# A change to a kernel

A Trainium2 kernel in raw Bass. Each change is traced through the code before it is run; then its result is given, and at the end why.

## The inputs

From the reference program:

~~~python
kernel_name = 'mk_gnn_ffn_d2_gnn_r16_1f936d'
~~~

The reference program's inputs, by name, type and shape:

~~~text
x: float32 [625, 512]
src: int32 [20000]
dst: int32 [20000]
L0_gnn_W_conv: float32 [512, 128]
L0_gnn_b_conv: float32 [128]
L0_gnn_W_lin: float32 [128, 512]
L0_gnn_b_lin: float32 [512]
L0_ffn_Wa: float32 [3, 160, 160]
L0_ffn_ba: float32 [3, 160]
L0_ffn_Ws: float32 [3, 160, 160]
L0_ffn_bs: float32 [3, 160]
L1_gnn_W: float32 [3, 512, 512]
L1_gnn_b: float32 [3, 512]
L1_ffn_Wr: float32 [15, 512]
L1_ffn_br: float32 [15]
L1_ffn_W1: float32 [16, 512, 2048]
L1_ffn_b1: float32 [16, 2048]
L1_ffn_W2: float32 [16, 2048, 512]
L1_ffn_b2: float32 [16, 512]
~~~

## The kernel

This version passes the check below. Parts that the changes do not touch are left out, as marked.

~~~python
from contextlib import ExitStack
import numpy as np
import concourse.bass as bass
from concourse import mybir
F32 = mybir.dt.float32
BF16 = mybir.dt.bfloat16
F16 = mybir.dt.float16
I32 = mybir.dt.int32
U32 = mybir.dt.uint32
ALU = mybir.AluOpType
ACT = mybir.ActivationFunctionType
AX = mybir.AxisListType
N_NODES, DIM, N_EDGES = 625, 512, 20000
NCH = 5
NC = N_NODES // NCH
KD = DIM // 128
HALF = (N_NODES + 1) // 2
NPAD = 2 * HALF
HALVES = ((0, HALF), (HALF, N_NODES))
EPS = 1e-5
RING = 4
GROUP = RING * NC
EG = N_EDGES // GROUP
DW = NC + 1
ACT_D = 2
GE = 160
GM, GT = 128, GE - 128
CASES = 4
NT = CASES + 1
NF = 5
RESULT = 100
NE, HID = 16, 2048
MH = HID // 128
SA, SB_ = 64, 32
SLOTS = SA + SB_
MORE = (N_NODES - 1) // SLOTS
MAX_PAIRS = NE // 2 + -(-MORE // 2)
TAB = 2 * MAX_PAIRS
ROUND = 12582912.0
def build(nc, x, src, dst, Wconv, bconv, Wlin, blin, Wa, ba, Ws, bs, Wg, bg, Wr, br, W1, b1, W2, b2, out):
    ctx = ExitStack()
    with ctx:
        ctx.enter_context(nc.allow_non_contiguous_dma(reason="small bias columns"))
        def sb(name, shape, dt=F32):
            return ctx.enter_context(nc.sbuf_tensor(name, shape, dt))
        def sem(name):
            return ctx.enter_context(nc.semaphore(name))
        w1_sb = [sb(f"w1_{b}", [128, KD, HID]) for b in range(2)]
        w2_sb = [sb(f"w2_{b}", [128, MH, DIM]) for b in range(2)]
        xs = sb("xs", [128, NCH, DIM])
        xn = sb("xn", [128, NCH, DIM])
        XT = sb("XT", [128, 4 * NPAD])
        H = sb("H", [128, NCH * DIM])
        FB = sb("FB", [128, 4 * NPAD])
        C = sb("C", [128, NCH, NPAD])
        G = sb("G", [128, KD * DIM])
# ... lines 57 to 62 left out
        iota = sb("iota", [128, NPAD], F16)
        rev = sb("rev", [128, NCH, 64], F16)
        stats = sb("stats", [128, NCH, 6])
        mv = sb("mv", [128, NCH, 2])
        rstd = sb("rstd", [128, NCH])
# ... lines 68 to 77 left out
        gidx = sb("gidx", [128, NCH], U32)
        ranges = sb("ranges", [1, 3, NCH], I32)
        tab = sb("tab", [1, TAB], I32)
        npairs_t = sb("npairs_t", [1, 1], I32)
# ... lines 82 to 84 left out
        P = ctx.enter_context(nc.psum_tensor("P", [128, 8, 512], F32))
        sqd = H[:, 1504:1504 + (ACT_D * DW + 1) // 2].bitcast(BF16)[:, 0:ACT_D * DW].rearrange("p (r n) -> p r n", r=ACT_D)
        assert RING * HALF + RING * DW // 2 <= 1504
        S = H[:, 0:RING * HALF].bitcast(BF16).rearrange("p (r n) -> p r n", r=RING)
        D = H[:, RING * HALF:RING * HALF + RING * DW // 2].bitcast(BF16).rearrange("p (r n) -> p r n", r=RING)
# ... lines 90 to 111 left out
        def ffn_features(layer, t):
            if t < CASES:
                return (FB if layer else XT)[:, t * N_NODES:(t + 1) * N_NODES]
            return H[:, layer * N_NODES:(layer + 1) * N_NODES]
        def ffn_group(g):
            layer, h, t = g // (2 * NT), g // NT % 2, g % NT
            return (layer, t) + HALVES[h]
        bg2_b = FB[:, 0:DIM]
        wr_nat = XT[0:15, 1280:1280 + DIM]
        h_sb = H[:, 0:3 * DIM].rearrange("p (t n) -> p t n", t=3)
        xT = [H[:, 1536 + b * KD * SLOTS:1536 + (b + 1) * KD * SLOTS].rearrange("p (k s) -> p k s", k=KD) for b in range(2)]
        hT = FB[:, 0:MH * SLOTS].rearrange("p (m s) -> p m s", m=MH)
        xr = [XT[0:SLOTS, b * DIM:(b + 1) * DIM] for b in range(2)]
        y_sb = [XT[:, 1024 + b * 384:1024 + (b + 1) * 384] for b in range(2)]
        b1_nat = G[:, 0:256].rearrange("p (h n) -> p h n", h=2)
        b1T = G[:, 256:512]
        bT = [G[:, 512 + b * MH:512 + (b + 1) * MH] for b in range(2)]
        b2g = C[0:NC, :, 0:DIM]
        x_dram = nc.dram_tensor("x_rows", [(TAB + 1) * SLOTS, DIM], F32, kind="Internal").ap()
        y_dram = nc.dram_tensor("y_rows", [TAB * SLOTS, DIM], F32, kind="Internal").ap()
        def sv(at, *dims):
            n = int(np.prod(dims))
            v = small[:, at:at + n]
            names = " ".join(f"d{i}" for i in range(len(dims)))
            if len(dims) > 1:
                v = v.rearrange(f"p ({names}) -> p {names}", **{f"d{i}": d for i, d in enumerate(dims)})
            return v
# ... lines 139 to 149 left out
        s_dve = sem("dve_chain")
        s_var, s_std, s_ln = sem("var_ready"), sem("std_ready"), sem("layernorm_ready")
# ... lines 152 to 156 left out
        s_blk, s_h0s = sem("block_counted"), sem("h0_scaled")
        s_sq, s_dis, s_disc, s_A = (sem(n) for n in ("sqrt_degree_ready", "dis_ready", "dis_col", "adjacency_ready"))
        s_dcp = sem("dis_col_product")
        s_agg0, s_agg0c, s_lin, s_x1 = sem("agg0_ready"), sem("agg0_copied"), sem("lin_ready"), sem("x1_ready")
        s_feat, s_fT, s_fTc, s_wmid, s_wmidc = (sem(n) for n in ("feat_ready", "featT", "featT_copied", "wmid_T", "wmid_copied"))
        s_fm, s_fd, s_fa, s_y3 = sem("ffn_mm"), sem("ffn_dve_copied"), sem("ffn_act_copied"), sem("ffn_out_ready")
        s_y3c, s_wint = sem("ffn_out_copied"), sem("win_tail_copied")
        s_xsum = sem("x1_plus_norm")
        s_gh, s_ghc, s_ga, s_gac, s_x3 = (sem(n) for n in ("gnn_h", "gnn_h_copied", "gnn_agg", "gnn_agg_copied", "x3_ready"))
        s_wrT, s_wrTc, s_lg, s_oh, s_rank, s_table = (sem(n) for n in ("wr_T", "wr_T_copied", "logits", "onehot16", "ranks", "table_ready"))
        s_scat, s_b2g, s_b1, s_b1T, s_b1Tc, s_x3b = (sem(n) for n in
            ("rows_scattered", "b2_gathered", "b1_in", "b1_transposed", "b1_copied", "x3_plus_b2"))
        s_xT, s_xTc = sem("tile_transposed"), sem("tile_copied")
        s_h, s_hc, s_hT, s_gelu, s_l2 = (sem(n) for n in ("hidden_bank", "hidden_copied", "hidden_transposed", "gelu_done", "expert_out"))
        s_bTc, s_ycp, s_w1u = sem("tile_bias_copied"), sem("y_copied"), sem("w1_rows_used")
        s_yst = [sem(f"y_stored{b}") for b in range(2)]
        s_gat, s_fin, s_out, s_stored = [sem(f"y_gathered{c}") for c in range(NCH)], sem("final_ready"), sem("out_stored"), sem("all_tiles_stored")
        block = ctx.enter_context(nc.Block())
        def rows16(n):
            return ((0, n // 16 * 16), (n // 16 * 16, n))
        n_zero, n_ffnw = [0], [0]
        @block.sync
        def _(sp):
            for i, e in enumerate((src, dst)):
                sp.dma_start(ei[:, i, :], e.rearrange("(g e) -> g e", e=GROUP)).then_inc(s_edges, 16)
            xv = x.rearrange("(c p) d -> p c d", p=NC)
            for a, b in rows16(NC):
                sp.dma_start(xs[a:b, :, :], xv[a:b]).then_inc(s_x, 16)
            sp.dma_start(wconv, Wconv.rearrange("(k p) n -> p k n", p=128)).then_inc(s_wconv, 16)
            sp.wait_ge(s_zero, 1)
            blk = SLOTS * NCH
            for rows, first in ((x_dram, 0), (y_dram, NE * SLOTS)):
                for at in range(first, rows.shape[0], blk):
                    k = min(blk, rows.shape[0] - at) // SLOTS
                    sp.dma_start(rows[at:at + k * SLOTS, :].rearrange("(p c) n -> p c n", p=SLOTS), xn[0:SLOTS, 0:k, :]).then_inc(s_yz, 16)
                    n_zero[0] += 16
            sp.dma_start(bconv_c[:, :], bconv.rearrange("(p a) -> p a", a=1)).then_inc(s_cols, 16)
            for l in range(2):
                sp.dma_start(bg_c[:, l, :], bg[l, :].rearrange("(k p) -> p k", p=128)).then_inc(s_cols, 16)
            sp.dma_start(br_b[0:NC, :], br.rearrange("(a n) -> a n", a=1).to_broadcast([NC, 15])).then_inc(s_cols, 16)
            for q, (w, b) in enumerate(((Wa, ba), (Ws, bs))):
                loads = [(wnat[:, q, :], w[1, 0:GM, 0:GM]),
# ... lines 199 to 229 left out
            sp.wait_ge(s_blk, NCH)
            sp.dma_start(blin_b[0:NC, :], blin.rearrange("(a n) -> a n", a=1).to_broadcast([NC, DIM])).then_inc(s_blin, 16)
            sp.wait_ge(s_h0, 2)
            sp.dma_start(wlin, Wlin).then_inc(s_wlin, 16)
            sp.wait_ge(s_y3, 3)
            for l in range(3):
# ... lines 236 to 238 left out
                if l == 0:
                    sp.dma_start(bg2_b[0:NC, :], bg[2:3, :].to_broadcast([NC, DIM])).then_inc(s_bg2, 16)
            sp.wait_ge(s_gh, NCH * 3)
            sp.dma_start(b1_nat, b1.rearrange("e (m p) -> (e m) p", p=128).rearrange("(h r) p -> r h p", h=2)).then_inc(s_b1, 16)
            def load_rows(b, i):
                sp.dma_start(xr[b], x_dram[bass.ds(i * SLOTS, SLOTS), :]).then_inc(s_xr[b], 16)
            sp.wait_ge(s_scat, 16 * NCH)
            load_rows(0, 0)
            load_rows(1, 1)
            sp.wait_ge(s_xT, 1)
            load_rows(0, 2)
            pairs = sp.value_load(npairs_t[0:1, 0:1], min_val=NE // 2, max_val=MAX_PAIRS)
            with sp.Fori(0, pairs - 1) as p:
                for b in range(2):
                    done = 2 * p + b + 1
                    e = sp.value_load(tab[0:1, bass.ds(done + 1, 1)], min_val=0, max_val=NE - 1)
                    for k in range(KD):
                        if k < KD - 1:
                            sp.wait_ge(s_w1u, (done - 1) * (KD - 1) + k + 1)
                        else:
                            sp.wait_ge(s_h, done * 3)
                        sp.dma_start(w1_sb[b][:, k, :], W1[bass.ds(e, 1), k * 128:(k + 1) * 128, :].rearrange("a p n -> (a p) n")).then_inc(s_w1[b], 16)
                    sp.wait_ge(s_xT, done + 1)
                    load_rows(1 - b, done + 2)
                    for q in range(4):
                        sp.wait_ge(s_l2, 4 * (done - 1) + q + 1)
                        sp.dma_start(w2_sb[b][:, 4 * q:4 * q + 4, :],
                                     W2[bass.ds(e, 1), q * DIM:(q + 1) * DIM, :].rearrange("a (m p) n -> p (a m) n", p=128)).then_inc(s_w2[b][q], 16)
            for c in range(NCH):
                sp.wait_ge(s_fin, c + 1)
                for i, (a, b) in enumerate(rows16(NC)):
                    sp.dma_start(out[c * NC + a:c * NC + b, :], xs[a:b, c, :]).then_inc(s_out, 16)
            sp.wait_ge(s_out, 16 * 2 * NCH)
        @block.gpsimd
        def _(pool):
            n = [0]
            def link(ins):
                n[0] += 1
                ins.then_inc(s_pool, 1)
                pool.wait_ge(s_pool, n[0])
            nc.gpsimd.iota(iota_i[:, :], pattern=[[1, NPAD]], base=0, channel_multiplier=0).then_inc(s_iota, 1)
            nc.gpsimd.iota(rev_i, pattern=[[0, NCH * 4], [-1, 16]], base=16, channel_multiplier=0).then_inc(s_rev, 1)
            nc.gpsimd.memset(wnat[:, 4, :], 0.0)
            nc.gpsimd.memset(w3_T[:, :, :], 0.0)
            nc.gpsimd.memset(xn[:, :, :], 0.0).then_inc(s_zero, 1)
            link(nc.gpsimd.memset(ident[:, :], 0.0))
            nc.gpsimd.affine_select(out=ident[:, :], in_=ident[:, :], compare_op=ALU.not_equal, fill=1.0, base=0,
                                    pattern=[[-1, 128]], channel_multiplier=1).then_inc(s_ident, 1)
            nc.gpsimd.iota(thr_i[:, :], pattern=[[SLOTS, 16]], base=SLOTS, channel_multiplier=0).then_inc(s_iota, 1)
            nc.gpsimd.memset(ones[:, :], 1.0).then_inc(s_ones, 1)
            link(nc.gpsimd.memset(ones16[:, :], 1.0))
            nc.gpsimd.affine_select(out=tri16[:, :], in_=ones16[:, :], compare_op=ALU.is_gt, fill=0.0, base=0,
                                    pattern=[[1, 128]], channel_multiplier=-1).then_inc(s_ones, 1)
            link(nc.gpsimd.memset(loops[:, :], 0.0))
            nc.gpsimd.affine_select(out=ident16, in_=ident16, compare_op=ALU.not_equal, fill=1.0, base=0,
                                    pattern=[[-1, NC]], channel_multiplier=1).then_inc(s_loops, 1)
            nc.gpsimd.memset(G[:, 1024:1024 + 4 * GE], 0.0).then_inc(s_winz, 1)
            pool.wait_ge(s_blin, 16)
            pool.wait_ge(s_ln, 1)
            nc.gpsimd.tensor_tensor(xs[0:NC, :, :], xs[0:NC, :, :],
                                    blin_b[0:NC, :].unsqueeze(1).to_broadcast([NC, NCH, DIM]), ALU.add).then_inc(s_xb, 1)
            pool.wait_ge(s_ln, 2)
            nc.gpsimd.tensor_tensor(xs[0:NC, :, :], xs[0:NC, :, :], xn[0:NC, :, :], ALU.add).then_inc(s_xsum, 1)
            pool.wait_ge(s_table, 1)
            for c in range(NCH):
                nc.gpsimd.indirect_dma_start(out=x_dram[:, :], out_offset=bass.IndirectOffsetOnAxis(ap=gidx[0:NC, c:c + 1], axis=0),
                                             in_=xn[0:NC, c, :], in_offset=None).then_inc(s_scat, 16)
            for c in range(NCH):
                nc.gpsimd.indirect_dma_start(out=b2g[:, c, :], out_offset=None, in_=b2,
                                             in_offset=bass.IndirectOffsetOnAxis(ap=lidx[0:NC, c:c + 1], axis=0)).then_inc(s_b2g, 16)
            pool.wait_ge(s_b2g, 16 * NCH)
            nc.gpsimd.tensor_tensor(xs[0:NC, :, :], xs[0:NC, :, :], b2g, ALU.add).then_inc(s_x3b, 1)
            pairs = pool.value_load(npairs_t[0:1, 0:1], min_val=NE // 2, max_val=MAX_PAIRS)
            for b in range(2):
                pool.wait_ge(s_yst[b], 96 * pairs + 96)
            pool.sem_inc(s_stored, 1)
            pool.wait_ge(s_stored, 1)
            for c in range(NCH):
                nc.gpsimd.indirect_dma_start(out=xn[0:NC, c, :], out_offset=None, in_=y_dram[:, :],
                                             in_offset=bass.IndirectOffsetOnAxis(ap=gidx[0:NC, c:c + 1], axis=0)).then_inc(s_gat[c], 16)
            for c in range(NCH):
                pool.wait_ge(s_gat[c], 16)
        @block.scalar
        def _(act):
            ln_no = [0]
            def sqrt_var():
                ln_no[0] += 1
                act.wait_ge(s_var, ln_no[0])
                nc.scalar.activation(rstd[0:NC, :], rstd[0:NC, :], ACT.Sqrt).then_inc(s_std, 1)
            tp_no = [0]
            def copy_chunk(c, bank):
                tp_no[0] += 1
                act.wait_ge(s_tp, tp_no[0])
                nc.scalar.activation(XTn[:, :, c * NC:(c + 1) * NC], P[:, bank, 0:KD * NC].rearrange("p (k n) -> p k n", k=KD),
                                     ACT.Copy).then_inc(s_tpc, 1)
            def copy_transposed():
                for c in range(NCH):
                    copy_chunk(c, c)
# ... lines 337 to 356 left out
            for t in range(NCH):
                if t < NCH - 1:
                    target_onehots(t + 1)
                act.wait_ge(s_blk, t + 1)
                nc.scalar.activation(dis_r[0:NC, t * NC:(t + 1) * NC], P[0:NC, 2 * (t % 3) + 1, NC:2 * NC], ACT.Sqrt).then_inc(s_sq, 1)
                if t == 0:
                    act.wait_ge(s_wmid, 1)
# ... lines 364 to 388 left out
            for l in range(2):
                for g in range(2 * KD):
                    m, (a, b) = g // 2, HALVES[g % 2]
                    act.wait_ge(s_ga, l * (2 * KD) + g + 1)
                    nc.scalar.activation(XTn[:, m, a:b], P[:, (5 + g) % 8, 0:b - a], ACT.Relu,
                                         bias=bg_c[:, l, m:m + 1]).then_inc(s_gac, 1)
            sqrt_var()
            copy_transposed()
            act.sem_inc(s_ycp, 1)
            for b in range(2):
                act.sem_inc(s_yst[b], 96)
            act.wait_ge(s_table, 1)
            pairs = act.value_load(npairs_t[0:1, 0:1], min_val=NE // 2, max_val=MAX_PAIRS)
            with act.Fori(0, pairs) as p:
                for b in range(2):
                    i = 2 * p + b
                    act.wait_ge(s_bTc, i + 1)
# ... lines 406 to 412 left out
                    act.wait_ge(s_hT, 3 * i + 3)
                    for m in range(MH):
                        g = nc.scalar.activation(hT[:, m, SA:SLOTS], P[:, 0, m * SB_:(m + 1) * SB_], ACT.Gelu, bias=bT[b][:, m:m + 1])
                        if m % 4 == 3:
                            g.then_inc(s_gelu, 1)
                    act.wait_ge(s_l2, 4 * i + 4)
                    act.wait_ge(s_yst[b], 96 * p + 96)
                    nc.scalar.activation(y_sb[b][:, 256:384], P[:, 5, 0:128], ACT.Copy)
                    nc.scalar.activation(y_sb[b][:, 0:256], P[:, 7, 0:256], ACT.Copy).then_inc(s_ycp, 1)
                    act.wait_ge(s_ycp, i + 2)
                    for g in range(2):
                        act.dma_start(y_dram[bass.ds(i * SLOTS, SA), g * 256:(g + 1) * 256], y_sb[b][g * SA:(g + 1) * SA, 0:256]).then_inc(s_yst[b], 16)
                    for g in range(4):
                        act.dma_start(y_dram[bass.ds(i * SLOTS + SA, SB_), g * 128:(g + 1) * 128], y_sb[b][g * SB_:(g + 1) * SB_, 256:384]).then_inc(s_yst[b], 16)
        @block.tensor
        def _(pe):
            pe.wait_ge(s_ident, 1)
            pe.wait_ge(s_er, 1)
            for i in range(2):
                for j in range(RING):
# ... lines 433 to 436 left out
            for i in range(2):
                mm = nc.tensor.matmul(P[0:1, 7, i * EG:(i + 1) * EG], stats[0:EG, 0, i:i + 1], ident[0:EG, 0:EG], start=True, stop=True)
            mm.then_inc(s_mmrow, 1)
            pe.wait_ge(s_ones, 2)
            pe.wait_ge(s_loops, 1)
            pe.wait_ge(s_range, 1)
            def count_block(t):
                b0 = 2 * (t % 3)
                odd = t % 2
                if t >= 3:
                    pe.wait_ge(s_A, t - 2)
                length = pe.value_load(ranges[0:1, 1, t:t + 1], min_val=1, max_val=EG)
                base = pe.value_load(ranges[0:1, 2, t:t + 1], min_val=0, max_val=NCH * EG)
                nc.tensor.matmul(P[0:NC, b0, 0:4 * NC], ident16, loops[0:NC, 0:4 * NC], start=True, stop=False, skip_group_check=True)
                nc.tensor.matmul(P[0:NC, b0 + 1, 0:2 * NC], ident16, loops[0:NC, 0:2 * NC], start=True, stop=False, skip_group_check=True)
                with pe.Fori(0, length) as u:
                    for j in range(RING):
                        pe.wait_ge(s_onehot, (base + u) * RING + j + 1)
                        if j < ACT_D:
                            pe.wait_ge(s_dhot, (base + u) * ACT_D + ACT_D + j + 1)
                        hot = D[0:NC, j, odd:odd + NC]
                        for m in range(NCH):
                            nc.tensor.matmul(P[0:NC, b0 + m // 4, (m % 4) * NC:(m % 4 + 1) * NC], S[0:NC, j, m * NC:(m + 1) * NC], hot,
                                             start=False, stop=False, skip_group_check=True)
                        nc.tensor.matmul(P[0:NC, b0 + 1, NC:2 * NC], ones16[0:NC, 0:NC], hot,
                                         start=False, stop=False, skip_group_check=True).then_inc(s_used, 1)
                nc.tensor.matmul(P[0:NC, b0 + 1, NC:2 * NC], ones16[0:NC, 0:NC], ident16, start=False, stop=False, skip_group_check=True)
                w = GROUP - t * NC
                nc.tensor.matmul(P[0:NC, b0, 0:4 * NC], ident16, loops[0:NC, w:w + 4 * NC], start=False, stop=True, skip_group_check=True)
                nc.tensor.matmul(P[0:NC, b0 + 1, 0:2 * NC], ident16, loops[0:NC, w + 4 * NC:w + 6 * NC],
                                 start=False, stop=True, skip_group_check=True).then_inc(s_blk, 1)
            def transpose_chunk(c, bank):
                for k in range(KD):
                    t = nc.tensor.transpose(P[:, bank, k * NC:(k + 1) * NC], xn[0:NC, c, k * 128:(k + 1) * 128], ident[0:NC, 0:NC])
                t.then_inc(s_tp, 1)
            def conv_chunk(c, bank, at):
                pe.wait_ge(s_tpc, c + 1)
                for k in range(KD):
                    mm = nc.tensor.matmul(P[0:NC, bank, at:at + 128], XTn[:, k, c * NC:(c + 1) * NC],
                                          wconv[:, k, :], start=(k == 0), stop=(k == KD - 1))
                if c >= 3:
                    mm.then_inc(s_h0, 1)
            count_block(0)
            pe.wait_ge(s_ffnw, n_ffnw[0])
# ... lines 481 to 483 left out
                nc.tensor.transpose(P[:, bank, at:at + 128], wnat[:, k, :], ident[:, :])
            for k in range(KD):
                t = nc.tensor.transpose(P[:, 7, k * 15:(k + 1) * 15], wr_nat[:, k * 128:(k + 1) * 128], ident[0:15, 0:15])
            t.then_inc(s_wmid, 1)
            count_block(1)
            pe.wait_ge(s_wmidc, 3)
            pe.wait_ge(s_ln, 1)
            pe.wait_ge(s_wconv, 16)
            transpose_chunk(0, 6)
            for t in range(2, NCH):
                count_block(t)
                conv_chunk(t - 2, 7, (t - 2) * 128)
                transpose_chunk(t - 1, 6)
            pe.wait_ge(s_A, 4)
            transpose_chunk(4, 0)
            conv_chunk(3, 7, 3 * 128)
            conv_chunk(4, 1, 0)
            ln_no = [1]
            def transpose_norm():
                ln_no[0] += 1
                pe.wait_ge(s_ln, ln_no[0])
                for c in range(NCH):
                    transpose_chunk(c, c)
            pe.wait_ge(s_dis, NCH)
            for c in range(NCH):
                mm = nc.tensor.matmul(P[0:NC, 5, 400 + c:401 + c], dis_r[0:1, c * NC:(c + 1) * NC], ones[0:1, 0:1], start=True, stop=True)
            mm.then_inc(s_dcp, 1)
            pe.wait_ge(s_h0s, 1)
            pe.wait_ge(s_A, NCH)
            for c in range(NCH):
                for i, (a, b) in enumerate(HALVES):
                    mm = nc.tensor.matmul(P[:, 2 + i, 0:b - a], h0[0:NC, c, :], C[0:NC, c, a:b], start=(c == 0), stop=(c == NCH - 1))
                    if c == NCH - 1:
                        mm.then_inc(s_agg0, 1)
            pe.wait_ge(s_agg0c, 2)
            pe.wait_ge(s_wlin, 16)
# ... lines 520 to 530 left out
            for g in range(4 * NT):
# ... lines 532 to 546 left out
                else:
                    nc.tensor.matmul(bank, wmid[:, 4, :], ffn_features(0, CASES)[:, a:b], start=True, stop=False, skip_group_check=True)
                    for c in range(CASES):
                        mm = nc.tensor.matmul(P[c * GT:(c + 1) * GT, g % 8, 0:b - a], wmid[:, 3, c * GT:(c + 1) * GT],
                                              ffn_features(0, c)[:, a:b], start=False, stop=True, skip_group_check=True)
                mm.then_inc(s_fm, 1)
            for h, (a, b) in enumerate(HALVES):
                done = 2 * NT + (h + 1) * NT
# ... lines 555 to 567 left out
            def gnn_h(l):
                pe.wait_ge(s_gw, 16 * (l + 1))
                for c in range(NCH):
                    for k in range(KD):
                        mm = nc.tensor.matmul(P[0:NC, c, :], XTn[:, k, c * NC:(c + 1) * NC], Gw[:, k, :], start=(k == 0), stop=(k == KD - 1))
                    mm.then_inc(s_gh, 1)
            pe.wait_ge(s_tpc, 2 * NCH)
            with pe.Fori(0, 2) as l:
                gnn_h(l)
                pe.wait_ge(s_ghc, l * NCH + NCH)
                for g in range(2 * KD):
                    m, (a, b) = g // 2, HALVES[g % 2]
                    for c in range(NCH):
                        mm = nc.tensor.matmul(P[:, (5 + g) % 8, 0:b - a], Hn[0:NC, c, m * 128:(m + 1) * 128], C[0:NC, c, a:b],
                                              start=(c == 0), stop=(c == NCH - 1))
                    mm.then_inc(s_ga, 1)
                pe.wait_ge(s_gac, l * (2 * KD) + 2 * KD)
            gnn_h(2)
            pe.wait_ge(s_ghc, 3 * NCH)
            for t in range(NCH):
                for c in range(NCH):
                    mm = nc.tensor.matmul(P[0:NC, (5 + t) % 8, :], C[0:NC, c, t * NC:(t + 1) * NC], Hn[0:NC, c, :],
                                          start=(c == 0), stop=(c == NCH - 1))
                mm.then_inc(s_ga, 1)
            pe.wait_ge(s_x3, NCH)
            transpose_norm()
            for c in range(NCH):
                pe.wait_ge(s_tpc, 2 * NCH + c + 1)
                for k in range(KD):
                    mm = nc.tensor.matmul(P[0:NC, 7, c * 15:(c + 1) * 15], XTn[:, k, c * NC:(c + 1) * NC], wr_T[:, k, :],
                                          start=(k == 0), stop=(k == KD - 1))
            mm.then_inc(s_lg, 1)
            pe.wait_ge(s_oh, 1)
            for c in range(NCH):
# ... lines 602 to 604 left out
            for c in range(NCH):
                mm = nc.tensor.matmul(P[0:NC, 6, 128:128 + NE], ones16[0:NC, 0:NC], oh16[0:NC, c, :], start=(c == 0), stop=(c == NCH - 1))
            mm.then_inc(s_rank, 1)
            pe.wait_ge(s_b1, 16)
            for h in range(2):
                t = nc.tensor.transpose(P[:, 5, h * 128:(h + 1) * 128], b1_nat[:, h, :], ident[:, :])
            t.then_inc(s_b1T, 1)
            def transpose_rows(use, b):
                pe.wait_ge(s_xr[b], 16 * use)
                for k in range(KD):
                    t = nc.tensor.transpose(P[:, 6, k * SLOTS:(k + 1) * SLOTS], xr[b][:, k * 128:(k + 1) * 128], ident[0:SLOTS, 0:SLOTS])
                t.then_inc(s_xT, 1)
            pe.wait_ge(s_table, 1)
            transpose_rows(1, 0)
            pairs = pe.value_load(npairs_t[0:1, 0:1], min_val=NE // 2, max_val=MAX_PAIRS)
            with pe.Fori(0, pairs) as p:
                for b in range(2):
                    i = 2 * p + b
                    pe.wait_ge(s_xTc, i + 1)
                    pe.wait_ge(s_w1[b], 16 * KD * (p + 1))
                    w1a = w1_sb[b][:, :, :].rearrange("p k (h j g n) -> p k h g j n", h=2, j=4, g=2)
                    for rd in range(2):
                        for k in range(KD):
                            for g in range(2):
                                mm = nc.tensor.matmul(P[g * SA:(g + 1) * SA, rd, :], xT[b][:, k, 0:SA], w1a[:, k, rd, g],
                                                      start=(k == 0), stop=(k == KD - 1))
                        mm.then_inc(s_h, 1)
                    w1b = w1_sb[b][:, :, :].rearrange("p k (j r n) -> p k r j n", j=4, r=4)
                    for k in range(KD):
# ... lines 634 to 637 left out
                                t = nc.tensor.transpose(P[:, 3 + rd, j * 128:(j + 1) * 128], h_sb[:, rd, j * 128:(j + 1) * 128], ident[:, :])
                            t.then_inc(s_hT, 1)
                        for g in range(4):
                            mm = nc.tensor.matmul(P[g * SB_:(g + 1) * SB_, 2, :], xT[b][:, k, SA:SLOTS], w1b[:, k, g],
                                                  start=(k == 0), stop=(k == KD - 1))
                        mm.then_inc(s_h if k == KD - 1 else s_w1u, 1)
                    transpose_rows(p + 1 + b, 1 - b)
                    def second_a(q):
                        pe.wait_ge(s_w2[b][q], 16 * (p + 1))
                        pe.wait_ge(s_gelu, 8 * i + q + 1)
                        for m in range(4 * q, 4 * q + 4):
                            for g in range(2):
                                nc.tensor.matmul(P[g * SA:(g + 1) * SA, 7, 0:256], hT[:, m, 0:SA], w2_sb[b][:, m, g * 256:(g + 1) * 256],
                                                 start=(m == 0), stop=(m == MH - 1))
                    def second_b(q):
                        pe.wait_ge(s_gelu, 8 * i + 4 + q + 1)
                        for m in range(4 * q, 4 * q + 4):
                            for g in range(4):
                                mm = nc.tensor.matmul(P[g * SB_:(g + 1) * SB_, 5, 0:128], hT[:, m, SA:SLOTS], w2_sb[b][:, m, g * 128:(g + 1) * 128],
                                                      start=(m == 0), stop=(m == MH - 1))
                        mm.then_inc(s_l2, 1)
                    pe.wait_ge(s_ycp, i + 1)
                    second_a(0)
# ... lines 661 to 671 left out
        def _(dve):
            n = [0]
            def link(ins):
                n[0] += 1
                ins.then_inc(s_dve, 1)
                dve.wait_ge(s_dve, n[0])
# ... lines 678 to 681 left out
            nc.vector.tensor_reduce(stats[0:EG, 0, 0:1], er[:, 1, :], AX.X, ALU.min)
            nc.vector.tensor_reduce(stats[0:EG, 0, 1:2], er[:, 1, :], AX.X, ALU.max).then_inc(s_mm, 1)
            dve.wait_ge(s_iota, 2)
            nc.vector.tensor_copy(thr[:, :], thr_i[:, :])
# ... lines 686 to 712 left out
            nc.vector.tensor_copy(ranges[0:1, 1, :], cnt)
            tt(ranges[0:1, 2, :], cum5, cnt, ALU.subtract).then_inc(s_range, 1)
            dve.wait_ge(s_range, 1)
            dve.sem_inc(s_used, RING)
            dve.sem_inc(s_dhot, ACT_D)
            def onehots(t):
                lo_g = dve.value_load(ranges[0:1, 0, t:t + 1], min_val=0, max_val=EG - 1)
                length = dve.value_load(ranges[0:1, 1, t:t + 1], min_val=1, max_val=EG)
                base = dve.value_load(ranges[0:1, 2, t:t + 1], min_val=0, max_val=NCH * EG)
                even = t * NC - t % 2
                with dve.Fori(0, length) as u:
                    for j in range(RING):
                        dve.wait_ge(s_used, (base + u) * RING + j + 1)
                        hot = ts(S[0:NC, j, :], iota[0:NC, :], ef[0:NC, 0, j, bass.ds(lo_g + u, 1)], None, ALU.is_equal)
                        if j >= ACT_D:
                            hot = ts(D[0:NC, j, :], iota[0:NC, even:even + DW], ef[0:NC, 1, j, bass.ds(lo_g + u, 1)], None, ALU.is_equal)
                        hot.then_inc(s_onehot, 1)
            def scale_block(t):
                cols = slice(t * NC, (t + 1) * NC)
                row = dis_r[0:NC, cols]
                dve.wait_ge(s_sq, t + 1)
                nc.vector.reciprocal(row, row).then_inc(s_dis, 1)
                dve.wait_ge(s_dis, t + 1)
                b0 = 2 * (t % 3)
                tt(C[0:NC, 0:4, cols], P[0:NC, b0, 0:4 * NC].rearrange("p (m n) -> p m n", m=4),
                   row.unsqueeze(1).to_broadcast([NC, 4, NC]), ALU.mult)
                tt(C[0:NC, 4, cols], P[0:NC, b0 + 1, 0:NC], row, ALU.mult).then_inc(s_A, 1)
            ln_no = [0]
            def norm(chunk_ready=None):
                for c in range(NCH):
                    if chunk_ready:
                        chunk_ready(c)
                    last = nc.vector.bn_stats(stats[0:NC, c, :], xs[0:NC, c, :])
                link(last)
                for c in range(NCH):
                    last = nc.vector.bn_aggr(mv[0:NC, c, :], stats[0:NC, c, :])
                link(last)
                ts(rstd[0:NC, :], mv[0:NC, :, 1], EPS, None, ALU.add).then_inc(s_var, 1)
                ln_no[0] += 1
                dve.wait_ge(s_std, ln_no[0])
                link(nc.vector.reciprocal(rstd[0:NC, :], rstd[0:NC, :]))
                for c in range(NCH):
                    last = ts(xn[0:NC, c, :], xs[0:NC, c, :], mv[0:NC, c, 0:1], rstd[0:NC, c:c + 1], ALU.subtract, ALU.mult)
                last.then_inc(s_ln, 1)
            onehots(0)
            dve.wait_ge(s_x, 32)
            dve.wait_ge(s_yz, n_zero[0])
            norm()
            for t in range(1, NCH):
                onehots(t)
# ... lines 763 to 767 left out
            dve.wait_ge(s_h0c, 2)
            tt(h0[0:NC], h0[0:NC], dis_c[0:NC, :].unsqueeze(2).to_broadcast([NC, NCH, 128]), ALU.mult).then_inc(s_h0s, 1)
            dve.wait_ge(s_xb, 1)
            def x1_chunk(c):
                dve.wait_ge(s_lin, c + 1)
                tt(xs[0:NC, c, :], xs[0:NC, c, :], P[0:NC, c, :], ALU.add).then_inc(s_x1, 1)
                dve.wait_ge(s_x1, c + 1)
            norm(x1_chunk)
            dve.wait_ge(s_ln, 2)
            dve.wait_ge(s_win, 16 * 20)
            nc.vector.tensor_copy(win_tail[0:2 * NF], win[0:2 * NF, :, GM:GE]).then_inc(s_wint, 1)
            gt, mx, t1 = sv(0, NCH, 64), sv(320, 4 * NCH), sv(340, 4 * NCH)
            m3, madd, msub, act2, nadd = sv(380, NCH, 3), sv(400, NCH), sv(405, NCH), sv(410, NCH), sv(415, NCH)
            stt(gt[0:NC], xn[0:NC, :, 16:80], 0.5, rev[0:NC, :, :], ALU.is_gt, ALU.mult)
            ts(m3[0:NC], xn[0:NC, :, 0:3], 0.5, None, ALU.is_gt)
# ... lines 783 to 786 left out
            stt(feat[0:NC, :, 0:2, :].rearrange("p c f s -> p c (f s)"), mx[0:NC, :].rearrange("p (c g) -> p c g", g=4), 0.0,
                t1[0:NC, :].rearrange("p (c g) -> p c g", g=4), ALU.is_gt, ALU.mult).then_inc(s_feat, 1)
            link(tt(madd[0:NC, :], m3[0:NC, :, 0], m3[0:NC, :, 1], ALU.mult))
            link(tt(nadd[0:NC, :], m3[0:NC, :, 0], madd[0:NC, :], ALU.subtract))
# ... lines 791 to 803 left out
            dve.wait_ge(s_y3, 1)
            ts(y3T[:, 0:HALF], P[0:2 * CASES, 4, 0:HALF], b3_c[:, 0:1], None, ALU.add).then_inc(s_y3c, 1)
            dve.wait_ge(s_y3, 3)
            y3 = P[0:NC, 6, 0:2 * CASES * NCH].rearrange("p (c n) -> p c n", c=NCH)
# ... lines 808 to 823 left out
            with dve.Fori(0, 3) as l:
                for c in range(NCH):
                    dve.wait_ge(s_gh, l * NCH + c + 1)
                    ts(Hn[0:NC, c, :], P[0:NC, c, :], dis_c[0:NC, c:c + 1], None, ALU.mult).then_inc(s_ghc, 1)
            dve.wait_ge(s_bg2, 16)
            def x3_chunk(c):
                dve.wait_ge(s_ga, 4 * KD + c + 1)
                link(tt(xn[0:NC, c, :], P[0:NC, (5 + c) % 8, :], bg2_b[0:NC, :], ALU.add))
                stt(xs[0:NC, c, :], xn[0:NC, c, :], 0.0, xs[0:NC, c, :], ALU.max, ALU.add).then_inc(s_x3, 1)
                dve.wait_ge(s_x3, c + 1)
            norm(x3_chunk)
            bits = sv(0, NCH, 15)
            level = [None, sv(80, NCH, 2), sv(90, NCH, 4), sv(110, NCH, 8), leaf]
            dve.wait_ge(s_lg, 1)
            dve.wait_ge(s_cols, 16 * 4)
            link(tt(bits[0:NC], P[0:NC, 7, 0:NCH * 15].rearrange("p (c n) -> p c n", n=15),
                    br_b[0:NC, :].unsqueeze(1).to_broadcast([NC, NCH, 15]), ALU.add))
# ... lines 841 to 862 left out
            def picked(to, values):
                link(tt(pick[0:NC], leaf[0:NC], values, ALU.mult))
                link(nc.vector.tensor_reduce(to[0:NC, :], pick[0:NC], AX.X, ALU.add))
            picked(rk, P[0:NC, 6, 0:NCH * NE].rearrange("p (c e) -> p c e", e=NE))
            picked(ce, cumx[0:NC, :].unsqueeze(1).to_broadcast([NC, NCH, NE]))
            picked(le, iota[0:NC, 0:NE].unsqueeze(1).to_broadcast([NC, NCH, NE]))
            link(tt(ce[0:NC, :], ce[0:NC, :], le[0:NC, :], ALU.subtract))
            link(stt(ge[0:NC, :], rk[0:NC, :], float(SLOTS), ce[0:NC, :], ALU.is_ge, ALU.mult))
            link(tt(ge[0:NC, :], ge[0:NC, :], le[0:NC, :], ALU.add))
            nc.vector.tensor_copy(lidx[0:NC, :], le[0:NC, :])
            stt(gidx[0:NC, :], ge[0:NC, :], float(SLOTS), rk[0:NC, :], ALU.mult, ALU.add)
            nc.vector.tensor_copy(eid[0:1, 0:NE], iota[0:1, 0:NE])
            link(tt(cmpq[0:1], cum[0:1, :].unsqueeze(1).to_broadcast([1, TAB - NE, NE]),
                    iota[0:1, 0:TAB - NE].unsqueeze(2).to_broadcast([1, TAB - NE, NE]), ALU.is_le))
            link(nc.vector.tensor_reduce(eid[0:1, NE:TAB], cmpq[0:1], AX.X, ALU.add))
            ts(tab[0:1, :], eid[0:1, :], float(NE - 1), None, ALU.min)
            link(ts(more[0:1, 0:4], iota[0:1, 0:4], 2.0, cum[0:1, NE - 1:NE], ALU.mult, ALU.is_lt))
            link(nc.vector.tensor_reduce(more[0:1, 4:5], more[0:1, 0:4], AX.X, ALU.add))
            ts(npairs_t[0:1, :], more[0:1, 4:5], float(NE // 2), None, ALU.add).then_inc(s_table, 1)
            dve.wait_ge(s_b1T, 1)
            nc.vector.tensor_copy(b1T, P[:, 5, 0:256]).then_inc(s_b1Tc, 1)
            def copy_inputs(i, b):
                dve.wait_ge(s_xT, i + 1)
                nc.vector.tensor_copy(xT[b], P[:, 6, 0:KD * SLOTS].rearrange("p (k s) -> p k s", k=KD)).then_inc(s_xTc, 1)
            dve.wait_ge(s_table, 1)
            copy_inputs(0, 0)
            dve.wait_ge(s_b1Tc, 1)
            pairs = dve.value_load(npairs_t[0:1, 0:1], min_val=NE // 2, max_val=MAX_PAIRS)
            with dve.Fori(0, pairs) as p:
                for b in range(2):
                    i = 2 * p + b
                    e = dve.value_load(tab[0:1, bass.ds(i, 1)], min_val=0, max_val=NE - 1)
                    for t in range(2):
                        dve.wait_ge(s_h, 3 * i + t + 1)
                        nc.vector.tensor_copy(h_sb[:, t, :], P[:, t, :]).then_inc(s_hc, 1)
                    nc.vector.tensor_copy(bT[b], b1T[:, bass.ds(e * MH, MH)]).then_inc(s_bTc, 1)
                    dve.wait_ge(s_h, 3 * i + 3)
                    nc.vector.tensor_copy(h_sb[:, 2, :], P[:, 2, :]).then_inc(s_hc, 1)
                    copy_inputs(i + 1, 1 - b)
            dve.wait_ge(s_x3b, 1)
            for c in range(NCH):
                dve.wait_ge(s_gat[c], 16)
                tt(xs[0:NC, c, :], xs[0:NC, c, :], xn[0:NC, c, :], ALU.add).then_inc(s_fin, 1)
_INS = ["x", "src", "dst", "L0_gnn_W_conv", "L0_gnn_b_conv", "L0_gnn_W_lin", "L0_gnn_b_lin", "L0_ffn_Wa", "L0_ffn_ba",
        "L0_ffn_Ws", "L0_ffn_bs", "L1_gnn_W", "L1_gnn_b", "L1_ffn_Wr", "L1_ffn_br", "L1_ffn_W1", "L1_ffn_b1",
        "L1_ffn_W2", "L1_ffn_b2"]
def kernel(**inputs):
# ... lines 910 to 915 left out
    for name in _INS:
        a = _np.ascontiguousarray(inputs[name])
        arrays[f"in_{name}"] = a
        args.append(nc.dram_tensor(f"in_{name}", a.shape, _mybir.dt.from_np(a.dtype), kind="ExternalInput").ap())
    args.append(nc.dram_tensor("out_0", (N_NODES, DIM), _mybir.dt.float32, kind="ExternalOutput").ap())
# ... lines 921 to 924 left out
~~~

## The check

Each version is built for the chip and then run in the instruction-level simulator with its race detector on. The run must end, and the outputs must be finite and agree with the reference within bounds. A version can fail by a data race, a semaphore race, a deadlock, NaN or inf, wrong values, a read of memory that it has not written, or a refusal by the build. The simulator fills memory that was never written with NaN and refuses most reads of bytes that still belong to an earlier tile.

## Change 1, to the kernel above

~~~diff
--- before.py
+++ after.py
@@ -123,6 +123,7 @@
         hT = FB[:, 0:MH * SLOTS].rearrange("p (m s) -> p m s", m=MH)
         xr = [XT[0:SLOTS, b * DIM:(b + 1) * DIM] for b in range(2)]
         y_sb = [XT[:, 1024 + b * 384:1024 + (b + 1) * 384] for b in range(2)]
+        sel = XT[:, 1792:1792 + NCH * SLOTS].rearrange("p (c s) -> p c s", c=NCH)
         b1_nat = G[:, 0:256].rearrange("p (h n) -> p h n", h=2)
         b1T = G[:, 256:512]
         bT = [G[:, 512 + b * MH:512 + (b + 1) * MH] for b in range(2)]
@@ -160,6 +161,7 @@
         s_agg0, s_agg0c, s_lin, s_x1 = sem("agg0_ready"), sem("agg0_copied"), sem("lin_ready"), sem("x1_ready")
         s_feat, s_fT, s_fTc, s_wmid, s_wmidc = (sem(n) for n in ("feat_ready", "featT", "featT_copied", "wmid_T", "wmid_copied"))
         s_fm, s_fd, s_fa, s_y3 = sem("ffn_mm"), sem("ffn_dve_copied"), sem("ffn_act_copied"), sem("ffn_out_ready")
+        s_keys, s_sel = sem("row_keys_ready"), sem("tile0_selector_ready")
         s_y3c, s_wint = sem("ffn_out_copied"), sem("win_tail_copied")
         s_xsum = sem("x1_plus_norm")
         s_gh, s_ghc, s_ga, s_gac, s_x3 = (sem(n) for n in ("gnn_h", "gnn_h_copied", "gnn_agg", "gnn_agg_copied", "x3_ready"))
@@ -172,6 +174,8 @@
         s_yst = [sem(f"y_stored{b}") for b in range(2)]
         s_gat, s_fin, s_out, s_stored = [sem(f"y_gathered{c}") for c in range(NCH)], sem("final_ready"), sem("out_stored"), sem("all_tiles_stored")
         block = ctx.enter_context(nc.Block())
+        ALL_CHUNKS = ((0, NCH),)
+        LAST_CHUNKS = ((0, 3), (3, 4), (4, 5))
         def rows16(n):
             return ((0, n // 16 * 16), (n // 16 * 16, n))
         n_zero, n_ffnw = [0], [0]
@@ -243,9 +247,7 @@
             def load_rows(b, i):
                 sp.dma_start(xr[b], x_dram[bass.ds(i * SLOTS, SLOTS), :]).then_inc(s_xr[b], 16)
             sp.wait_ge(s_scat, 16 * NCH)
-            load_rows(0, 0)
             load_rows(1, 1)
-            sp.wait_ge(s_xT, 1)
             load_rows(0, 2)
             pairs = sp.value_load(npairs_t[0:1, 0:1], min_val=NE // 2, max_val=MAX_PAIRS)
             with sp.Fori(0, pairs - 1) as p:
@@ -294,12 +296,12 @@
                                     pattern=[[-1, NC]], channel_multiplier=1).then_inc(s_loops, 1)
             nc.gpsimd.memset(G[:, 1024:1024 + 4 * GE], 0.0).then_inc(s_winz, 1)
             pool.wait_ge(s_blin, 16)
-            pool.wait_ge(s_ln, 1)
+            pool.wait_ge(s_ln, NCH)
             nc.gpsimd.tensor_tensor(xs[0:NC, :, :], xs[0:NC, :, :],
                                     blin_b[0:NC, :].unsqueeze(1).to_broadcast([NC, NCH, DIM]), ALU.add).then_inc(s_xb, 1)
-            pool.wait_ge(s_ln, 2)
+            pool.wait_ge(s_ln, 2 * NCH)
             nc.gpsimd.tensor_tensor(xs[0:NC, :, :], xs[0:NC, :, :], xn[0:NC, :, :], ALU.add).then_inc(s_xsum, 1)
-            pool.wait_ge(s_table, 1)
+            pool.wait_ge(s_keys, 1)
             for c in range(NCH):
                 nc.gpsimd.indirect_dma_start(out=x_dram[:, :], out_offset=bass.IndirectOffsetOnAxis(ap=gidx[0:NC, c:c + 1], axis=0),
                                              in_=xn[0:NC, c, :], in_offset=None).then_inc(s_scat, 16)
@@ -308,9 +310,10 @@
                                              in_offset=bass.IndirectOffsetOnAxis(ap=lidx[0:NC, c:c + 1], axis=0)).then_inc(s_b2g, 16)
             pool.wait_ge(s_b2g, 16 * NCH)
             nc.gpsimd.tensor_tensor(xs[0:NC, :, :], xs[0:NC, :, :], b2g, ALU.add).then_inc(s_x3b, 1)
+            pool.wait_ge(s_table, 1)
             pairs = pool.value_load(npairs_t[0:1, 0:1], min_val=NE // 2, max_val=MAX_PAIRS)
             for b in range(2):
-                pool.wait_ge(s_yst[b], 96 * pairs + 96)
+                pool.wait_ge(s_yst[b], 32 * pairs + 32)
             pool.sem_inc(s_stored, 1)
             pool.wait_ge(s_stored, 1)
             for c in range(NCH):
@@ -320,11 +323,12 @@
                 pool.wait_ge(s_gat[c], 16)
         @block.scalar
         def _(act):
-            ln_no = [0]
-            def sqrt_var():
-                ln_no[0] += 1
-                act.wait_ge(s_var, ln_no[0])
-                nc.scalar.activation(rstd[0:NC, :], rstd[0:NC, :], ACT.Sqrt).then_inc(s_std, 1)
+            batch_no = [0]
+            def sqrt_var(batches=ALL_CHUNKS):
+                for first, end in batches:
+                    batch_no[0] += 1
+                    act.wait_ge(s_var, batch_no[0])
+                    nc.scalar.activation(rstd[0:NC, first:end], rstd[0:NC, first:end], ACT.Sqrt).then_inc(s_std, 1)
             tp_no = [0]
             def copy_chunk(c, bank):
                 tp_no[0] += 1
@@ -392,11 +396,11 @@
                     act.wait_ge(s_ga, l * (2 * KD) + g + 1)
                     nc.scalar.activation(XTn[:, m, a:b], P[:, (5 + g) % 8, 0:b - a], ACT.Relu,
                                          bias=bg_c[:, l, m:m + 1]).then_inc(s_gac, 1)
-            sqrt_var()
+            sqrt_var(LAST_CHUNKS)
             copy_transposed()
             act.sem_inc(s_ycp, 1)
             for b in range(2):
-                act.sem_inc(s_yst[b], 96)
+                act.sem_inc(s_yst[b], 32)
             act.wait_ge(s_table, 1)
             pairs = act.value_load(npairs_t[0:1, 0:1], min_val=NE // 2, max_val=MAX_PAIRS)
             with act.Fori(0, pairs) as p:
@@ -416,14 +420,14 @@
                         if m % 4 == 3:
                             g.then_inc(s_gelu, 1)
                     act.wait_ge(s_l2, 4 * i + 4)
-                    act.wait_ge(s_yst[b], 96 * p + 96)
+                    act.wait_ge(s_yst[b], 32 * p + 32)
                     nc.scalar.activation(y_sb[b][:, 256:384], P[:, 5, 0:128], ACT.Copy)
                     nc.scalar.activation(y_sb[b][:, 0:256], P[:, 7, 0:256], ACT.Copy).then_inc(s_ycp, 1)
                     act.wait_ge(s_ycp, i + 2)
-                    for g in range(2):
-                        act.dma_start(y_dram[bass.ds(i * SLOTS, SA), g * 256:(g + 1) * 256], y_sb[b][g * SA:(g + 1) * SA, 0:256]).then_inc(s_yst[b], 16)
-                    for g in range(4):
-                        act.dma_start(y_dram[bass.ds(i * SLOTS + SA, SB_), g * 128:(g + 1) * 128], y_sb[b][g * SB_:(g + 1) * SB_, 256:384]).then_inc(s_yst[b], 16)
+                    act.dma_start(y_dram[bass.ds(i * SLOTS, SA), :].rearrange("s (g n) -> g s n", g=2),
+                                  y_sb[b][:, 0:256]).then_inc(s_yst[b], 16)
+                    act.dma_start(y_dram[bass.ds(i * SLOTS + SA, SB_), :].rearrange("s (g n) -> g s n", g=4),
+                                  y_sb[b][:, 256:384]).then_inc(s_yst[b], 16)
         @block.tensor
         def _(pe):
             pe.wait_ge(s_ident, 1)
@@ -487,7 +491,7 @@
             t.then_inc(s_wmid, 1)
             count_block(1)
             pe.wait_ge(s_wmidc, 3)
-            pe.wait_ge(s_ln, 1)
+            pe.wait_ge(s_ln, NCH)
             pe.wait_ge(s_wconv, 16)
             transpose_chunk(0, 6)
             for t in range(2, NCH):
@@ -501,8 +505,8 @@
             ln_no = [1]
             def transpose_norm():
                 ln_no[0] += 1
-                pe.wait_ge(s_ln, ln_no[0])
                 for c in range(NCH):
+                    pe.wait_ge(s_ln, (ln_no[0] - 1) * NCH + c + 1)
                     transpose_chunk(c, c)
             pe.wait_ge(s_dis, NCH)
             for c in range(NCH):
@@ -614,8 +618,13 @@
                 for k in range(KD):
                     t = nc.tensor.transpose(P[:, 6, k * SLOTS:(k + 1) * SLOTS], xr[b][:, k * 128:(k + 1) * 128], ident[0:SLOTS, 0:SLOTS])
                 t.then_inc(s_xT, 1)
+            pe.wait_ge(s_sel, 1)
+            for k in range(KD):
+                for c in range(NCH):
+                    mm = nc.tensor.matmul(P[:, 6, k * SLOTS:(k + 1) * SLOTS], xn[0:NC, c, k * 128:(k + 1) * 128], sel[0:NC, c, :],
+                                          start=(c == 0), stop=(c == NCH - 1))
+            mm.then_inc(s_xT, 1)
             pe.wait_ge(s_table, 1)
-            transpose_rows(1, 0)
             pairs = pe.value_load(npairs_t[0:1, 0:1], min_val=NE // 2, max_val=MAX_PAIRS)
             with pe.Fori(0, pairs) as p:
                 for b in range(2):
@@ -641,7 +650,7 @@
                             mm = nc.tensor.matmul(P[g * SB_:(g + 1) * SB_, 2, :], xT[b][:, k, SA:SLOTS], w1b[:, k, g],
                                                   start=(k == 0), stop=(k == KD - 1))
                         mm.then_inc(s_h if k == KD - 1 else s_w1u, 1)
-                    transpose_rows(p + 1 + b, 1 - b)
+                    transpose_rows(p + 1, 1 - b)
                     def second_a(q):
                         pe.wait_ge(s_w2[b][q], 16 * (p + 1))
                         pe.wait_ge(s_gelu, 8 * i + q + 1)
@@ -737,23 +746,23 @@
                 tt(C[0:NC, 0:4, cols], P[0:NC, b0, 0:4 * NC].rearrange("p (m n) -> p m n", m=4),
                    row.unsqueeze(1).to_broadcast([NC, 4, NC]), ALU.mult)
                 tt(C[0:NC, 4, cols], P[0:NC, b0 + 1, 0:NC], row, ALU.mult).then_inc(s_A, 1)
-            ln_no = [0]
-            def norm(chunk_ready=None):
-                for c in range(NCH):
-                    if chunk_ready:
-                        chunk_ready(c)
-                    last = nc.vector.bn_stats(stats[0:NC, c, :], xs[0:NC, c, :])
-                link(last)
-                for c in range(NCH):
-                    last = nc.vector.bn_aggr(mv[0:NC, c, :], stats[0:NC, c, :])
-                link(last)
-                ts(rstd[0:NC, :], mv[0:NC, :, 1], EPS, None, ALU.add).then_inc(s_var, 1)
-                ln_no[0] += 1
-                dve.wait_ge(s_std, ln_no[0])
-                link(nc.vector.reciprocal(rstd[0:NC, :], rstd[0:NC, :]))
-                for c in range(NCH):
-                    last = ts(xn[0:NC, c, :], xs[0:NC, c, :], mv[0:NC, c, 0:1], rstd[0:NC, c:c + 1], ALU.subtract, ALU.mult)
-                last.then_inc(s_ln, 1)
+            batch_no = [0]
+            def norm(chunk_ready=None, batches=ALL_CHUNKS):
+                for first, end in batches:
+                    for c in range(first, end):
+                        if chunk_ready:
+                            chunk_ready(c)
+                        last = nc.vector.bn_stats(stats[0:NC, c, :], xs[0:NC, c, :])
+                    link(last)
+                    for c in range(first, end):
+                        last = nc.vector.bn_aggr(mv[0:NC, c, :], stats[0:NC, c, :])
+                    link(last)
+                    ts(rstd[0:NC, first:end], mv[0:NC, first:end, 1], EPS, None, ALU.add).then_inc(s_var, 1)
+                    batch_no[0] += 1
+                    dve.wait_ge(s_std, batch_no[0])
+                    link(nc.vector.reciprocal(rstd[0:NC, first:end], rstd[0:NC, first:end]))
+                    for c in range(first, end):
+                        ts(xn[0:NC, c, :], xs[0:NC, c, :], mv[0:NC, c, 0:1], rstd[0:NC, c:c + 1], ALU.subtract, ALU.mult).then_inc(s_ln, 1)
             onehots(0)
             dve.wait_ge(s_x, 32)
             dve.wait_ge(s_yz, n_zero[0])
@@ -773,7 +782,7 @@
                 tt(xs[0:NC, c, :], xs[0:NC, c, :], P[0:NC, c, :], ALU.add).then_inc(s_x1, 1)
                 dve.wait_ge(s_x1, c + 1)
             norm(x1_chunk)
-            dve.wait_ge(s_ln, 2)
+            dve.wait_ge(s_ln, 2 * NCH)
             dve.wait_ge(s_win, 16 * 20)
             nc.vector.tensor_copy(win_tail[0:2 * NF], win[0:2 * NF, :, GM:GE]).then_inc(s_wint, 1)
             gt, mx, t1 = sv(0, NCH, 64), sv(320, 4 * NCH), sv(340, 4 * NCH)
@@ -831,7 +840,7 @@
                 link(tt(xn[0:NC, c, :], P[0:NC, (5 + c) % 8, :], bg2_b[0:NC, :], ALU.add))
                 stt(xs[0:NC, c, :], xn[0:NC, c, :], 0.0, xs[0:NC, c, :], ALU.max, ALU.add).then_inc(s_x3, 1)
                 dve.wait_ge(s_x3, c + 1)
-            norm(x3_chunk)
+            norm(x3_chunk, LAST_CHUNKS)
             bits = sv(0, NCH, 15)
             level = [None, sv(80, NCH, 2), sv(90, NCH, 4), sv(110, NCH, 8), leaf]
             dve.wait_ge(s_lg, 1)
@@ -870,7 +879,10 @@
             link(stt(ge[0:NC, :], rk[0:NC, :], float(SLOTS), ce[0:NC, :], ALU.is_ge, ALU.mult))
             link(tt(ge[0:NC, :], ge[0:NC, :], le[0:NC, :], ALU.add))
             nc.vector.tensor_copy(lidx[0:NC, :], le[0:NC, :])
-            stt(gidx[0:NC, :], ge[0:NC, :], float(SLOTS), rk[0:NC, :], ALU.mult, ALU.add)
+            link(stt(key[0:NC, :], ge[0:NC, :], float(SLOTS), rk[0:NC, :], ALU.mult, ALU.add))
+            nc.vector.tensor_copy(gidx[0:NC, :], key[0:NC, :]).then_inc(s_keys, 1)
+            tt(sel[0:NC], iota[0:NC, 0:SLOTS].unsqueeze(1).to_broadcast([NC, NCH, SLOTS]),
+               key[0:NC, :].unsqueeze(2).to_broadcast([NC, NCH, SLOTS]), ALU.is_equal).then_inc(s_sel, 1)
             nc.vector.tensor_copy(eid[0:1, 0:NE], iota[0:1, 0:NE])
             link(tt(cmpq[0:1], cum[0:1, :].unsqueeze(1).to_broadcast([1, TAB - NE, NE]),
                     iota[0:1, 0:TAB - NE].unsqueeze(2).to_broadcast([1, TAB - NE, NE]), ALU.is_le))
~~~

### Trace

1. Hunks in order.
 - `sel` = XT[:, 1792:2272], shape [128, 5, 96].
 - New semaphores `s_keys` and `s_sel`.
 - `ALL_CHUNKS` is one batch; `LAST_CHUNKS` is three.
 - SP drops `load_rows(0, 0)` and `sp.wait_ge(s_xT, 1)`.
 - Pool: `s_ln` thresholds 5 and 10, the scatter gated by `s_keys`, and a later `s_table` wait. The `s_yst` count becomes 32 per tile.
 - ACT: `sqrt_var` by batch, initial 32, two stores per tile instead of six.
 - PE: `s_ln` thresholds, tile 0 formed by matmul from `xn` and `sel` into bank 6, `transpose_rows(p + 1, 1 - b)`.
 - DVE: `norm` by batch with `s_ln` per chunk. `key`, `gidx`, `sel` are written and `s_keys`/`s_sel` raised before the table.

2. Does `sel` overlap live bytes? XT has 4*626 = 2504 columns, so 2272 fits. `xr` takes 0:1024 and `y_sb` takes 1024:1792, so both are clear of it. The earlier feature view `XTn` is last read by the logits matmuls, and DVE passes `dve.wait_ge(s_lg, 1)` before writing `sel`. Closed.

3. Norm counts. Calls one and two add 5 each to `s_ln`: pool waits 5, then 10; PE waits 5; DVE waits 10. `s_var`/`s_std` run 1, 2, 3, then 4, 5, 6 for columns 0:3, 3:4, 4:5. ACT calls `sqrt_var(LAST_CHUNKS)`, so its `batch_no` matches if the omitted earlier calls are unchanged. For the last norm PE has `ln_no` 4 if the steps for the two norms before it sit in the omitted lines, and waits 16..20. The wait `pe.wait_ge(s_x3, NCH)` stays ahead of the transposes, so banks 0 and 1 are not overwritten while `x3_chunk(3)` and `x3_chunk(4)` read them.

4. Tile 0 by matmul: is the product right? Output is [128, 96], lhsT `xn[0:125, c, 128 cols]`, rhs `sel[0:125, c, 96]`, both fp32, 384 columns in bank 6. Each k group finishes over c = 0..4 before the next `start`. The Trainium skill's PSUM page says such a start clears bits, not data, so finished groups survive. A row with key below 96 is expert 0 with rank below 96; unused slots get zero columns, matching the zeroed `x_dram`. Key values are small integers, exact in fp32, and iota 0..95 is exact in fp16.
 Bank 6 was last read by DVE in `picked(rk, ...)`, which is linked before `sel`; where `cum` and `cumx` live is left out. The first definition of `key` is not printed either.

5. Row-buffer counts. First loads are tile 1 into xr[1] and tile 2 into xr[0], each making 16. PE at p = 0: b = 0 waits `s_xr[1]` 16 (tile 1), b = 1 waits `s_xr[0]` 16 (tile 2). In the SP loop, done = 1 waits `s_xT` 2 and loads tile 3 into xr[1]; done = 2 waits 3 and loads tile 4 into xr[0]. At the middle trip p = 4, `s_xr` must be 80, five loads each. With P pairs, the last SP trip loads tile 2P, and PE ends with 16P on both. Balanced. Dropping the `s_xT` wait leaves no reader of xr[0] unprotected, since tile 0 no longer goes through it.

6. Output stores. Initial 32, then two stores of 16: before tile p of buffer b the total is 32p + 32, and pool waits `32 * pairs + 32`. The dst is [2, 64, 256] against src [128, 256], likewise [4, 32, 128] against [128, 128]. Element counts and order agree (partition g*64 + s). The partition step stays on dim 0 of the SBUF side. Whether the builder takes unequal ranks is not shown.

7. The table readers. DVE writes `npairs_t` and raises `s_table` last; `tab` is written shortly before it. Who orders each reader?
 - ACT: `act.wait_ge(s_table, 1)`.
 - PE: `pe.wait_ge(s_table, 1)`.
 - Pool: the added `pool.wait_ge(s_table, 1)`.
 - DVE: its own wait.
 - SP: `sp.wait_ge(s_scat, 16 * NCH)`, two loads, then `sp.value_load(npairs_t[0:1, 0:1], ...)`.
 
 Formerly SP was covered twice: the scatter followed pool's `s_table` wait, and `s_xT` >= 1 followed PE's `s_table` wait. Both are gone.

8. Is there another path to SP? `s_scat` now descends from `pool.wait_ge(s_keys, 1)`, and `s_keys` is raised by the `gidx` copy. After that copy DVE still issues `sel`, `eid`, `cmpq`, the reductions, the `tab` write, `more` and the `npairs_t` write. SP's earlier waits (`s_gh`, `s_y3`) precede routing altogether. SP's two `load_rows` are issued without waiting for completion and carry no dependency on the table. So nothing orders DVE's write of `npairs_t` before SP's read. The first `tab` read, `sp.value_load(tab[0:1, bass.ds(done + 1, 1)], ...)`, also stands before any wait in the loop body and is equally open. Five scatters of about 2 µs probably let DVE finish first in time, but time is no ordering edge.

9. Remaining places. The b2 gather into C and the scatter now run alongside the DVE table code; `lidx` is written before `gidx` on the FIFO Vector queue, ahead of `s_keys`. The home of `cmpq` is left out. The final gather into `xn` is behind `s_yst`, which descends from PE's later work, so it follows the tile 0 matmuls. No cycle appears: PE waits `s_b1`, then `s_sel`; DVE waits `s_b1T` after `s_table`.

10. Weighing: counts, tile 0 and stores hold. The unordered pair of step 8 is present on every schedule and is met when SP loads `npairs_t`; the unseen `key` and the unequal-rank stores are only possible build objections. The forecast is a data race on `npairs_t` (then `tab`) between DVE and SP.

Verdict before the run: it fails with a data race (chance of passing: 10 in 100).

### Result

The version failed with a data race.

~~~text
RaceCondition: Single-core race (core 0)
READ(npairs_t) without proper synchronization with prior op WRITE(npairs_t) which is DVE instruction #481, but this READ is only synchronized with DVE instructions through #473.
Prior Instruction I-3167 : DVE TensorScalarPtr wait:S[dve_chain]>=81 out=[dt.int32@npairs_t_set:[[1, 1], [1, 1]]] in=[dt.float32@small_set+724:[[728, 1], [1, 1]], 8] op0=AluOpType.add reverse0=False op1=AluOpType.bypass reverse1=False apply_transpose=False is_tensor_scalar_addr=False is_scalar_tensor_tensor=False is_tensor_tensor_scan=False negate_second_output=False  update:S[table_ready]++1
Current Instruction I-156 :  SP TensorLoad out=[R[SP_tmp_load_npairs_t_155]] in=[dt.int32@npairs_t_set:[[1, 1], [1, 1]]] 
~~~

## Trying a fix

Steps 7 and 8 found it. The pair is DVE #481, which writes `npairs_t` with `update:S[table_ready]++1`, and SP's I-156 `TensorLoad`, covered only through #473. SP needs its own `s_table` wait before that load; there it also covers the loop's `tab` reads.

~~~diff
--- before.py
+++ after.py
@@ -250,4 +250,5 @@
             load_rows(1, 1)
             load_rows(0, 2)
+            sp.wait_ge(s_table, 1)
             pairs = sp.value_load(npairs_t[0:1, 0:1], min_val=NE // 2, max_val=MAX_PAIRS)
             with sp.Fori(0, pairs - 1) as p:
~~~

`s_table` is raised by the `npairs_t` write itself, behind the `tab` write on the same queue, so both SP reads become ordered. It rises once and never falls; DVE reaches it without needing the rows that SP loads next, so no cycle arises. The early scatter and gather stay on `s_keys`. The remaining risk is a second fault hidden behind this one, in the left-out homes of `key` and `cmpq` or in the merged stores. Chance of passing: 87 in 100.

The patched version passed the check.

The patched version passed, so the wait gives SP the missing order and no second fault showed in the simulator; it was not run on a chip. The patch cures the fault and adds no more order than SP's two kinds of table read need. `load_rows(1, 1)` and `load_rows(0, 2)` still precede the wait, and the scatter stays behind `s_keys`, so the change keeps its early scatter and its early row loads.

## Why change 1 failed

The rule that decides the case is that engines are ordered only by semaphores, as the Trainium skill's overview says. Before the change, `pool.wait_ge(s_table, 1)` ahead of the scatter, and PE's wait on it ahead of the tile 0 transpose that raised `s_xT`, carried the table's order to SP.

On a chip nothing orders the pair either, and a stale count would give SP a wrong trip number. Whether the scatters' latency always hides the eight instructions is not run, so actual harm is unclear.

The trace in hindsight. The forecast of the trace was right. Steps 7 and 8 decided it and hold: they named both lost paths and the exact pair, and the message confirms the pair.

The recounts hold: 2504 columns in XT, `s_xr` 80 at p = 4, 16P at the end, `s_ln` 16 to 20 for the last norm, 32 per tile in `s_yst`.

The patched version keeps the unequal-rank stores and `key`, so the check accepts both. The open `tab` read of step 8 is closed by the same added wait. Step 2 on where `XTn` lives, step 3 on the earlier `sqrt_var` and `ln_no` steps, step 4 on `key` and `cum`, and step 9 on `cmpq` rested on left-out lines. Step 8's "probably let DVE finish first" was a guess, not run.

To carry over. When a wait is moved to an earlier signal or a wait is deleted, list every engine that reached other data through it, here SP's `npairs_t` and `tab` loads behind `s_scat` and `s_xT`, and find for each a remaining semaphore path from the last write.
